# A change to a kernel

A Trainium2 kernel in raw Bass. Each change is traced through the code before it is run; then its result is given, and at the end why.

## The inputs

From the reference program:

~~~python
kernel_name = 'mk_adj_resnorm_d1_adj_r2_8d99d3'
~~~

The reference program's inputs, by name, type and shape:

~~~text
x: float32 [2048, 256]
adj: int32 [2048, 2048]
nodemask: int32 [2048]
L0_gnn_h_target: float32 [2048, 256]
L0_gnn_ln1_scale: float32 [256]
L0_gnn_ln1_bias: float32 [256]
L0_gnn_Wq: float32 [256, 256]
L0_gnn_bq: float32 [256]
L0_gnn_Wk: float32 [256, 256]
L0_gnn_bk: float32 [256]
L0_gnn_Wv: float32 [256, 256]
L0_gnn_bv: float32 [256]
L0_gnn_Wo: float32 [256, 256]
L0_gnn_bo: float32 [256]
L0_gnn_ln2_scale: float32 [256]
L0_gnn_ln2_bias: float32 [256]
L0_gnn_W1: float32 [256, 1024]
L0_gnn_W2: float32 [1024, 256]
~~~

## The kernel

This version passes the check below. Parts that the changes do not touch are left out, as marked.

~~~python
from contextlib import ExitStack
import concourse.bass as bass
from concourse import mybir
ALU = mybir.AluOpType
ACT = mybir.ActivationFunctionType
AX = mybir.AxisListType
F32 = mybir.dt.float32
BF16 = mybir.dt.bfloat16
I32 = mybir.dt.int32
U32 = mybir.dt.uint32
P = 128
EPS = 1e-5
NEG = -1e30
NO_EDGE = -1e29
TINY = 1e-30
LOWEST = -3.0e38
ds = bass.ds
def graph_attention(nc, x, adj, nodemask, h_target, ln1_scale, ln1_bias, Wq, bq, Wk, bk, Wv, bv, Wo, bo,
                    ln2_scale, ln2_bias, W1, W2, out):
    N, D = x.shape
    H = 8
    HD = D // H
    DF = W1.shape[1]
    TILES = N // P
    DK = D // P
    FK = DF // P
    CH = 512
    CT = CH // P
    CHUNKS = N // CH
    Q_SCALE = 1.0 / float(HD) ** 0.5
    G = 8
    UT = 2 * G
    UNITS = N // UT
    UPT = P // UT
    SLOTS = P // 2
    SEGS = N // CH
    SEG_PICKS = 24
    CAND = SEGS * SEG_PICKS
    KV = 2 * D
    SEL = 4
    HT = H // DK * UT
    HALF = N // 2
    HPG = 4
    GROUPS = H // HPG
    QUARTERS = 4
    LR = 4
    DENSE_UNITS = TILES * H
    ctx = ExitStack()
    with ctx:
        def sb(name, shape, dt=F32):
            return ctx.enter_context(nc.sbuf_tensor(name, shape, dt))
        def sem(name):
            return ctx.enter_context(nc.semaphore(name))
        ht_dram = nc.dram_tensor("ht_scratch", (N, D), F32).ap()
        kv_dram = nc.dram_tensor("kv_scratch", (N, KV), F32).ap()
        ctx_dram = nc.dram_tensor("ctx_scratch", (N, D), F32).ap()
# ... lines 57 to 80 left out
        keys = h_tok[:, :, :, :, :].rearrange("p r s c d -> p r (s c d)")
        cand = sb("cand", [P, 2, SEGS, SEG_PICKS])
        picks = sb("picks", [P, 2, SLOTS])
        spill = sb("spill", [P, 2, SEGS + 1])
        spill_max = sb("spill_max", [P, 1])
        spill_all = sb("spill_all", [1, 1])
        dense_flag = sb("dense_flag", [1, 1], I32)
        picks_t = sb("picks_t", [P, UNITS], I32)
        source = sb("source", [P, UNITS], I32)
        code = sb("code", [P, UNITS], I32)
        bits = sb("bits", [P, G, UNITS], I32)
        keys_iota = q_t[:, 0, :].bitcast(I32)
        slot_mask = sb("slot_mask", [P, UNITS, UT], BF16)
        arena = sb("arena", [P, 8 * N])
        work = sb("work", [P, 4 * N])
        edges = arena[:, :].bitcast(BF16).rearrange("p (t n) -> p t n", t=TILES)
        h_feat = work[:, 0:2 * DK * CH].rearrange("p (s k n) -> p s k n", s=2, k=DK)
        at = 2 * DK * CH
        wkv = work[:, at:at + DK * KV].rearrange("p (k n) -> p k n", k=DK)
        at += DK * KV
        wq_sb = work[:, at:at + DK * D].rearrange("p (k n) -> p k n", k=DK)
        at += DK * D
        ln1_bc = work[:, at:at + 2 * D].rearrange("p (w n) -> p w n", w=2)
        at += 2 * D
        bkv_bc = work[:, at:at + KV]
        at += KV
        kv_out = work[:, at:at + CT * KV].rearrange("p (r n) -> p r n", r=CT)
        at += CT * KV
        bq_col = work[:, at:at + DK]
        bq_scaled = work[:, at + DK:at + 2 * DK]
        kv_ring = arena[:, 0:UPT * KV].rearrange("p (r n) -> p r n", r=UPT)
        at = UPT * KV
        k_t = arena[:, at:at + 2 * D].rearrange("p (r k n) -> p r k n", r=2, k=DK)
        at += 2 * D
        prob = arena[:, at:at + 2 * P].rearrange("p (r n) -> p r n", r=2)
        at += 2 * P
        prob_t = arena[:, at:at + 2 * P].rearrange("p (r n) -> p r n", r=2)
        at += 2 * P
        weighed_sb = arena[:, at:at + UPT * D].rearrange("p (r n) -> p r n", r=UPT)
        at += UPT * D
        sel_sb = arena[:, at:at + 2 * D].rearrange("p (r n) -> p r n", r=2)
        q_blocks = sb("q_blocks", [P, DK, UPT, HT])
        mask_rows = sb("mask_rows", [P, UPT, H, UT], BF16)
        source_ring = sb("source_ring", [P, UPT], U32)
        row_max = sb("row_max", [P, UPT])
        neg_max = sb("neg_max", [P, UPT])
        row_sum = sb("row_sum", [P, UPT])
        row_sum_up = sb("row_sum_up", [P, UPT])
        row_recip = sb("row_recip", [P, UPT])
        logits = arena[:, 0:LR * N].rearrange("p (r n) -> p r n", r=LR)
        probs_t = arena[:, LR * N:(LR + 2) * N].rearrange("p (r s n) -> p r s n", r=2, s=TILES)
        k_rows = arena[:, LR * N:(LR + 2) * N].rearrange("p (t n) -> p t n", t=TILES)
        v_all = arena[:, (LR + 2) * N:(LR + 4) * N].rearrange("p (t n) -> p t n", t=TILES)
        kt_all = work[:, 0:DK * N].rearrange("p (k n) -> p k n", k=DK)
        q_tile = work[:, DK * N:DK * N + DK * P].rearrange("p (k n) -> p k n", k=DK)
        rowmax = sb("rowmax", [P, H, 2])
        negmax = sb("negmax", [P, H])
        sums = sb("sums", [P, H])
        recip = sb("recip", [P, HPG])
        ctx_part = sb("ctx_part", [P, HPG * P])
        ctx_sum = sb("ctx_sum", [P, HPG, HD])
        ctx_norm = sb("ctx_norm", [P, D])
        w1_sb = sb("w1_sb", [P, DK, DF])
        w2_sb = sb("w2_sb", [P, FK, D])
        wo_sb = sb("wo_sb", [P, DK, D])
        fin_bc = sb("fin_bc", [P, 3, D])
        bo_bc, scale2_bc, bias2_bc = (fin_bc[:, w, :] for w in range(3))
        gelu_t = arena[:, 0:FK * P].rearrange("p (k n) -> p k n", k=FK)
        ctx_t = arena[:, N:N + DK * P].rearrange("p (k n) -> p k n", k=DK)
        h2_t = arena[:, N + D:N + 2 * D].rearrange("p (k n) -> p k n", k=DK)
        in3 = arena[:, 2 * N:2 * N + 6 * D].rearrange("p (r w n) -> p r w n", r=2, w=3)
        h2 = arena[:, 3 * N:3 * N + 2 * D].rearrange("p (r n) -> p r n", r=2)
        res = arena[:, 4 * N:4 * N + D]
        res2 = arena[:, 4 * N + D:4 * N + 2 * D]
        y_out = arena[:, 5 * N:5 * N + 2 * D].rearrange("p (r n) -> p r n", r=2)
        bank = [ctx.enter_context(nc.psum_tensor(f"bank{i}", [P, CH], F32)) for i in range(4)]
        score = [ctx.enter_context(nc.psum_tensor(f"score{i}", [P, HALF], F32)) for i in range(2)]
        banks = [b[:, :] for b in bank] + [score[i][:, j * CH:(j + 1) * CH] for i in range(2) for j in range(2)]
        k_ps, s_ps, p_ps, o_ps, sel_ps = banks[0:2], banks[2:4], banks[4], banks[5:7], banks[7]
        turned = bank[0:2]
        ctx_ps = bank[2]
        back_ps = bank[3]
        def dram_tiles(a):
            return a.rearrange("(c t p) d -> p c t d", p=P, t=CT)
        ln_loaded = sem("ln_loaded")
        weights_loaded = sem("weights_loaded")
        x_loaded = [[sem(f"x_loaded{s}{r}") for r in range(2)] for s in range(2)]
        adj_loaded = [sem(f"adj_loaded{r}") for r in range(2)]
        const_step = sem("const_step")
        ident_ready = sem("ident_ready")
        const_ready = sem("const_ready")
        iota_ready = sem("iota_ready")
        small_step = sem("small_step")
        node_ready = sem("node_ready")
        stat_step = sem("stat_step")
        var_ready = sem("var_ready")
        rstd_ready = sem("rstd_ready")
        stat_done = sem("stat_done")
        centred = sem("centred")
        scaled = sem("scaled")
        ln1_done = sem("ln1_done")
        ht_saved = sem("ht_saved")
        edges_ready = sem("edges_ready")
        degree_ready = sem("degree_ready")
        h_turned = sem("h_turned")
        h_copied = sem("h_copied")
        kv_projected = sem("kv_projected")
        kv_ready = sem("kv_ready")
        kv_saved = [sem(f"kv_saved{r}") for r in range(CT)]
        mean_summed = sem("mean_summed")
        mean_ready = sem("mean_ready")
        q_projected = sem("q_projected")
        q_copied = sem("q_copied")
        coded = sem("coded")
        keys_ready = sem("keys_ready")
        pick_step = sem("pick_step")
        spill_turned = sem("spill_turned")
        flag_ready = sem("flag_ready")
        picks_turned = sem("picks_turned")
        mask_cleared = sem("mask_cleared")
        picks_ready = sem("picks_ready")
        source_ready = sem("source_ready")
        q_blocks_ready = sem("q_blocks_ready")
        mask_rows_ready = sem("mask_rows_ready")
        gathered = [sem(f"gathered{r}") for r in range(UPT)]
        k_turned = sem("k_turned")
        k_copied = sem("k_copied")
        scored = sem("scored")
        max_done = sem("max_done")
        neg_done = sem("neg_done")
        exp_done = sem("exp_done")
        p_turned = sem("p_turned")
        p_copied = sem("p_copied")
        weighed = sem("weighed")
        norm_step = sem("norm_step")
        o_ready = sem("o_ready")
        selected = sem("selected")
        sel_copied = sem("sel_copied")
        sel_saved = [sem(f"sel_saved{r}") for r in range(2)]
        rows_ready = sem("rows_ready")
        kt_turned = sem("kt_turned")
        kt_copied = sem("kt_copied")
        adj_again = sem("adj_again")
        mask_ready = sem("mask_ready")
        q_stacked = [sem(f"q_stacked{g}") for g in range(GROUPS)]
        scores_ready = sem("scores_ready")
        masked = sem("masked")
        negmax_ready = sem("negmax_ready")
        probs_ready = sem("probs_ready")
        quarter_turned = sem("quarter_turned")
        copied_act = sem("copied_act")
        copied_dve = sem("copied_dve")
        ctx_done = sem("ctx_done")
        ctx_copied = sem("ctx_copied")
        ctx_back = sem("ctx_back")
        ctx_step = sem("ctx_step")
        ctx_ready = sem("ctx_ready")
        ctx_saved = sem("ctx_saved")
        path_done = sem("path_done")
        weights3_loaded = sem("weights3_loaded")
        rows_loaded = [sem(f"rows_loaded{r}") for r in range(2)]
        empty_ready = sem("empty_ready")
        ctx_filled = sem("ctx_filled")
        ctxt_turned = sem("ctxt_turned")
        ctxt_copied = sem("ctxt_copied")
        attn_ready = sem("attn_ready")
        ln2_step = sem("ln2_step")
        rstd2_ready = sem("rstd2_ready")
        rstd3_ready = sem("rstd3_ready")
        h2_turned = sem("h2_turned")
        h2_copied = sem("h2_copied")
        hidden_ready = sem("hidden_ready")
        gelu_ready = sem("gelu_ready")
        ff_ready = sem("ff_ready")
        ln3_step = sem("ln3_step")
        y_saved = [sem(f"y_saved{r}") for r in range(2)]
        lone_waits = {eng.engine: sem(f"lone_waits_{n}") for n, eng in (("sp", nc.sync), ("dve", nc.vector), ("pool", nc.gpsimd))}
        block = ctx.enter_context(nc.Block())
        N_LN = 3
        N_WEIGHTS = 7
        N_WEIGHTS3 = 6
        ENGINES = 5
        ROUNDS = SEG_PICKS // 8
        SPILL_STEP = 2 * (SEGS * (2 * ROUNDS - 1) + 2 * (SLOTS // 8) - 1 + 2) + 1
        KEYS = 2 * SEGS
        def wait_alone(eng, semaphore, value):
            eng.wait_ge(semaphore, value)
            eng.sem_inc(lone_waits[eng.engine], 1)
        def is_first(t):
            return isinstance(t, int) and t == 0
        def is_last(t):
            return isinstance(t, int) and t == TILES - 1
        def read_flag(eng):
            eng.wait_ge(flag_ready, 1)
            return eng.value_load(dense_flag[0:1, 0:1], min_val=0, max_val=1)
        def tiles_loop(eng, body):
            body(0)
            with eng.Fori(1, TILES - 1) as t:
                body(t)
            body(TILES - 1)
        @block.sync
        def _(sp):
            sp.dma_start(node_i[:, :], nodemask.rearrange("(t p) -> p t", p=P),
                         allow_slow_non_contiguous=True).then_inc(ln_loaded, 16)
            for w, a in enumerate((ln1_scale, ln1_bias)):
                sp.dma_start(ln1_bc[:, w, :], a.partition_broadcast(P)).then_inc(ln_loaded, 16)
            def load_x(s, c):
                src = dram_tiles(x if s == 0 else h_target)
                sp.dma_start(h_tok[:, c % 2, s, :, :], src[:, c, :, :]).then_inc(x_loaded[s][c % 2], 16)
            def load_adj(t):
                sp.dma_start(adj_sb[:, t % 2, :], adj[t * P:(t + 1) * P, :]).then_inc(adj_loaded[t % 2], 16)
            def load_w(dst, a):
                sp.dma_start(dst, a.rearrange("(k p) n -> p k n", p=P)).then_inc(weights_loaded, 16)
            for s in range(2):
                load_x(s, 0)
            load_w(wkv[:, :, 0:D], Wk)
            load_w(wkv[:, :, D:KV], Wv)
            load_adj(0)
            load_w(wq_sb, Wq)
            sp.dma_start(bkv_bc[:, 0:D], bk.partition_broadcast(P)).then_inc(weights_loaded, 16)
            sp.dma_start(bkv_bc[:, D:KV], bv.partition_broadcast(P)).then_inc(weights_loaded, 16)
            sp.dma_start(bq_col, bq.rearrange("(k p) -> p k", p=P),
                         allow_slow_non_contiguous=True).then_inc(weights_loaded, 16)
            sp.dma_start(fin_bc[:, 0, :], bo.partition_broadcast(P)).then_inc(weights_loaded, 16)
            load_adj(1)
            for s in range(2):
                load_x(s, 1)
            def save_kv(c):
                for i in range(CT):
                    t = CT * c + i
                    sp.wait_ge(kv_ready, t + 1)
                    sp.dma_start(kv_dram[t * P:(t + 1) * P, :], kv_out[:, i, :]).then_inc(kv_saved[i], 16)
            def next_adj(t):
                if t < TILES:
                    sp.wait_ge(edges_ready, t - 1)
                    load_adj(t)
            for c in range(CHUNKS):
                next_adj(CT * c + 2)
                if c > 0:
                    save_kv(c - 1)
                next_adj(CT * c + 3)
                sp.wait_ge(ln1_done, 2 * CT * (c + 1))
                sp.dma_start(dram_tiles(ht_dram)[:, c, :, :], h_tok[:, c % 2, 1, :, :]).then_inc(ht_saved, 16)
                if c + 2 < CHUNKS:
                    for s in range(2):
                        sp.wait_ge(h_turned, 2 * c + s + 1)
                        if s == 1:
                            sp.wait_ge(ht_saved, 16 * (c + 1))
                        load_x(s, c + 2)
                next_adj(CT * c + 4)
                next_adj(CT * c + 5)
            save_kv(CHUNKS - 1)
            for dst, a in ((w1_sb, W1), (w2_sb, W2), (wo_sb, Wo)):
                sp.dma_start(dst[:, :, :], a.rearrange("(k p) n -> p k n", p=P)).then_inc(weights3_loaded, 16)
            for w, a in enumerate((bo, ln2_scale, ln2_bias)):
                if w == 0:
                    sp.wait_ge(weights_loaded, 16 * N_WEIGHTS)
                sp.dma_start(fin_bc[:, w, :], a.partition_broadcast(P)).then_inc(weights3_loaded, 16)
            flag = read_flag(sp)
            with sp.If(flag == 0):
                def save_selected(k, slot):
                    wait_alone(sp, sel_copied, k + 1)
                    for j in range(SEL):
                        sp.dma_start(ctx_dram[ds(k * SEL * UT + j * UT, UT), :],
                                     sel_sb[32 * j:32 * j + UT, slot, :]).then_inc(sel_saved[slot], 16)
                for slot in range(2):
                    sp.sem_inc(sel_saved[slot], 1)
                with sp.Fori(0, TILES) as t:
                    for slot in range(2):
                        save_selected(2 * t + slot, slot)
                for slot in range(2):
                    sp.wait_ge(sel_saved[slot], 16 * SEL * TILES + 1)
                sp.sem_inc(path_done, 1)
            with sp.Else():
                for r in range(CT):
                    sp.wait_ge(kv_saved[r], 16 * CHUNKS)
                sp.wait_ge(coded, KEYS)
                kv_rows = kv_dram.rearrange("(t p) n -> p t n", p=P)
                sp.dma_start(k_rows, kv_rows[:, :, 0:D]).then_inc(rows_ready, 16)
                sp.dma_start(v_all, kv_rows[:, :, D:KV]).then_inc(rows_ready, 16)
                sp.dma_start(adj_sb[:, 0, :], adj[0:P, :]).then_inc(adj_again, 16)
                sp.wait_ge(kv_projected, TILES)
                sp.wait_ge(q_copied, DK * CHUNKS)
                def load_q(t, g):
                    sp.dma_start(q_tile[:, g, :], q_t[:, g, ds(t * P, P)]).then_inc(q_stacked[g], 16)
                sp.wait_ge(mean_ready, 1)
                for g in range(GROUPS):
                    load_q(0, g)
                def attend(t):
                    if not is_last(t):
                        wait_alone(sp, mask_ready, t + 1)
                        sp.dma_start(adj_sb[:, 0, :], adj[ds((t + 1) * P, P), :]).then_inc(adj_again, 16)
                        for g in range(GROUPS):
                            wait_alone(sp, scores_ready, 2 * (t * H + HPG * (g + 1)))
                            load_q(t + 1, g)
                    wait_alone(sp, ctx_ready, GROUPS * (t + 1))
                    sp.dma_start(ctx_dram[ds(t * P, P), :], ctx_norm[:, :]).then_inc(ctx_saved, 16)
                with sp.Fori(0, TILES - 1) as t:
                    attend(t)
                attend(TILES - 1)
                sp.wait_ge(ctx_saved, 16 * TILES)
                sp.sem_inc(path_done, 1)
            sp.wait_ge(path_done, ENGINES)
            sp.wait_ge(ht_saved, 16 * CHUNKS)
            def load_rows(t, r):
                for w, a in enumerate((ctx_dram, ht_dram, x)):
                    sp.dma_start(in3[:, r, w, :], a[ds(t * P, P), :]).then_inc(rows_loaded[r], 16)
            def save_rows(t, r):
                wait_alone(sp, ln3_step, 6 * t + 6)
                sp.dma_start(out[ds(t * P, P), :], y_out[:, r, :]).then_inc(y_saved[r], 16)
            load_rows(0, 0)
            load_rows(1, 1)
            def finish(i, last):
                for r in range(2):
                    save_rows(2 * i + r, r)
                    if not last:
                        load_rows(2 * i + 2 + r, r)
            with sp.Fori(0, TILES // 2 - 1) as i:
                finish(i, False)
            finish(TILES // 2 - 1, True)
            for r in range(2):
                sp.wait_ge(y_saved[r], 16 * (TILES // 2))
            for r in range(CT):
                sp.wait_ge(kv_saved[r], 16 * CHUNKS)
        @block.gpsimd
        def _(pool):
            def select_step(n, out_ap, pattern, base, fill):
                pool.wait_ge(const_step, n)
                pool.affine_select(out=out_ap, in_=out_ap, compare_op=ALU.not_equal, fill=fill, base=base,
                                   pattern=pattern, channel_multiplier=1).then_inc(const_step, 1)
            pool.memset(ident[:, :], 0.0).then_inc(const_step, 1)
            select_step(1, ident[:, :], [[-1, P]], 0, 1.0)
            pool.wait_ge(const_step, 2)
            pool.memset(minus_half[:, :], -0.5).then_inc(ident_ready, 1)
            pool.wait_ge(ident_ready, 1)
            def rsqrt1(n):
                s = n % 2
                pool.wait_ge(var_ready, n + 1)
                pool.tensor_tensor(rstd[:, s, :], var_eps[:, s, :], minus_half[:, :], ALU.pow).then_inc(rstd_ready, 1)
            def scale1(c, s):
                pool.wait_ge(centred, CT * (2 * c + s + 1))
                rows = h_tok[:, c % 2, s, :, :]
                pool.tensor_tensor(rows, rows, ln1_bc[:, 0:1, :].to_broadcast([P, CT, D]), ALU.mult).then_inc(scaled, 1)
            def constants():
                pool.iota(keys_iota, pattern=[[1, N]], base=0,
                          channel_multiplier=0).then_inc(iota_ready, 1)
                pool.memset(mean_ones[:, :], 1.0 / N).then_inc(const_ready, 1)
                pool.memset(code_weights[:, :, :], 0.0).then_inc(const_step, 1)
                n = 3
                for g in range(2):
                    for b in range(G):
                        select_step(n, code_weights[:, g, P - UPT:P], [[-UT, UPT]], -(G * g + b), float(2 ** b))
                        n += 1
                pool.wait_ge(const_step, n)
                pool.memset(slot_mask[:, :, :], NEG).then_inc(mask_cleared, 1)
                pool.memset(pick_rows[:, :], 0.0).then_inc(const_ready, 1)
            for c in range(CHUNKS):
                for s in range(2):
                    rsqrt1(2 * c + s)
                for s in range(2):
                    scale1(c, s)
                if c == 0:
                    constants()
            flag = read_flag(pool)
            with pool.If(flag == 0):
                pool.wait_ge(picks_ready, 1)
                pool.wait_ge(q_copied, DK * CHUNKS)
                pool.wait_ge(coded, KEYS)
                for r in range(CT):
                    pool.wait_ge(kv_saved[r], 16 * CHUNKS)
                def fill_q(half, slot, first):
                    if not first:
                        pool.wait_ge(scored, SEL * (half - 1))
                    for k in range(DK):
                        q_units = q_t[:, k, ds(half * SEL * UT, SEL * UT)].rearrange("p (u a t) -> p u a t", u=SEL, a=1)
                        pool.tensor_tensor(
                            q_blocks[:, k, slot:slot + SEL, :].rearrange("p u (q t) -> p u q t", q=HPG),
                            q_units.to_broadcast([P, SEL, HPG, UT]),
                            quadrant[:, :].rearrange("p (a q b) -> p a q b", a=1, b=1).to_broadcast([P, SEL, HPG, UT]),
                            ALU.mult).then_inc(q_blocks_ready, 1)
                def gather(t, h):
                    u = t * UPT + h
                    if h % SEL == 0:
                        if not is_first(t):
                            pool.wait_ge(gathered[h + SEL - 1], 16 * t)
                        pool.tensor_copy(source_ring[:, h:h + SEL], source[:, ds(u, SEL)].bitcast(U32)).then_inc(
                            source_ready, 1)
                        wait_alone(pool, source_ready, 2 * t + h // SEL + 1)
                    if not is_first(t):
                        wait_alone(pool, weighed, u - UPT + 1)
                    pool.indirect_dma_start(kv_ring[:, h, :], None, kv_dram[:, :],
                                            bass.IndirectOffsetOnAxis(ap=source_ring[:, h:h + 1], axis=0)).then_inc(
                                                gathered[h], 16)
                def sparse(t):
                    for h in range(UPT):
                        gather(t, h)
                        if h == 2:
                            fill_q(2 * t + 1, SEL, is_first(t))
                        if h == 6 and not is_last(t):
                            fill_q(2 * t + 2, 0, False)
# ... lines 481 to 487 left out
            def rsqrt2(t):
                pool.wait_ge(ln2_step, 8 * t + 5)
                pool.tensor_tensor(rstd[:, 0, 0:1], var_eps[:, 0, 0:1], minus_half[:, 0:1], ALU.pow).then_inc(rstd2_ready, 1)
            def rsqrt3(t):
                pool.wait_ge(ln3_step, 6 * t + 5)
                pool.tensor_tensor(rstd[:, 1, 0:1], var_eps[:, 1, 0:1], minus_half[:, 0:1], ALU.pow).then_inc(rstd3_ready, 1)
# ... lines 494 to 501 left out
            def turn_chunk(c, s):
                pe.wait_ge(ln1_done, CT * (2 * c + s + 1))
                if c > 0:
                    pe.wait_ge(h_copied, DK * (2 * c + s - 1))
                for k in range(DK):
                    for t in range(CT):
                        mm = pe.transpose(banks[2 * s + k][:, t * P:(t + 1) * P],
                                          h_tok[:, c % 2, s, t, k * P:(k + 1) * P], ident[:, :])
                mm.then_inc(h_turned, 1)
            def sum_mean(c):
                for i in range(CT):
                    t = CT * c + i
                    pe.wait_ge(kv_ready, t + 1)
                    pe.matmul(banks[7][:, 0:D], mean_ones[:, :], kv_out[:, i, D:KV], start=(t == 0),
                              stop=(t == TILES - 1)).then_inc(mean_summed, 1)
# ... lines 517 to 526 left out
            def project_q(c):
                pe.wait_ge(h_copied, DK * (2 * c + 2))
                for m in range(DK):
                    if c > 0 or m > 0:
                        pe.wait_ge(q_copied, DK * c + m)
                    for k in range(DK):
                        mm = pe.matmul(banks[6], wq_sb[:, k, m * P:(m + 1) * P], h_feat[:, 1, k, :],
                                       start=(k == 0), stop=(k == DK - 1))
                    mm.then_inc(q_projected, 1)
# ... lines 536 to 567 left out
                def turn_k(t, v):
                    u, h = t * UPT + v, v % UPT
                    pe.wait_ge(gathered[h], 16 * (t + v // UPT + 1))
                    if not (is_first(t) and v < 2):
                        pe.wait_ge(k_copied, u - 1)
                    for k in range(DK):
                        mm = pe.transpose(k_ps[v % 2][:, k * P:(k + 1) * P], kv_ring[:, h, k * P:(k + 1) * P], ident[:, :])
                    mm.then_inc(k_turned, 1)
# ... lines 576 to 589 left out
                def turn_p(t, v):
                    u = t * UPT + v
                    pe.wait_ge(exp_done, u + 1)
                    if not (is_first(t) and v == 0):
                        pe.wait_ge(p_copied, u)
                    pe.transpose(p_ps[:, 0:P], prob[:, v % 2, :], ident[:, :]).then_inc(p_turned, 1)
                def weigh(t, v):
                    u, h = t * UPT + v, v % UPT
                    pe.wait_ge(p_copied, u + 1)
                    if not (is_first(t) and v < 2):
                        pe.wait_ge(o_ready, u - 1)
                    pe.matmul(o_ps[v % 2][:, 0:D], prob_t[:, v % 2, :], kv_ring[:, h, D:KV], start=True,
                              stop=True).then_inc(weighed, 1)
# ... lines 603 to 682 left out
                def turn_back(n, first):
                    pe.wait_ge(ctx_copied, n + 1)
                    if not first:
                        pe.wait_ge(ctx_step, 2 * n - 1)
                    for i in range(HPG):
                        mm = pe.transpose(back_ps[:, i * P:(i + 1) * P], ctx_part[:, i * P:(i + 1) * P], ident[:, :])
                    mm.then_inc(ctx_back, 1)
                def attend(t):
                    first = isinstance(t, int) and t == 0
                    last = isinstance(t, int) and t == TILES - 1
                    for h in range(H):
                        hs, ts = (h + 3) % H, t + (h + 3) // H
                        hw, tw = (h - 1) % H, t + (h - 1) // H
                        more = not (last and h + 3 >= H)
                        before = not (first and h == 0)
                        turn_quarter(t, h, 0, first and h == 0)
                        if before:
                            weigh_half(tw, hw, 0, first)
                        turn_quarter(t, h, 1, first and h == 0)
                        if more:
                            score_half(ts, hs, 0, False)
                        turn_quarter(t, h, 2, first and h == 0)
                        if before:
                            weigh_half(tw, hw, 1, first)
                        turn_quarter(t, h, 3, first and h == 0)
                        if more:
                            score_half(ts, hs, 1, False)
                        if h == 5:
                            turn_back(GROUPS * t, first)
                        if h == 1 and not first:
                            turn_back(GROUPS * t - 1, False)
# ... lines 714 to 741 left out
            def turn_h2(t, r, first):
                pe.wait_ge(ln2_step, 8 * t + 8)
                if not first:
                    pe.wait_ge(h2_copied, t)
                for k in range(DK):
                    mm = pe.transpose(ctx_ps[:, k * P:(k + 1) * P], h2[:, r, k * P:(k + 1) * P], ident[:, :])
                mm.then_inc(h2_turned, 1)
# ... lines 749 to 758 left out
            def mlp_out(t):
                pe.wait_ge(gelu_ready, 2 * t + 2)
                if not is_first(t):
                    pe.wait_ge(ln3_step, 6 * t - 5)
                for f in range(FK):
                    mm = pe.matmul(back_ps[:, 0:D], gelu_t[:, f, :], w2_sb[:, f, :], start=(f == 0), stop=(f == FK - 1))
                mm.then_inc(ff_ready, 1)
# ... lines 766 to 782 left out
        def _(act):
            def copy_chunk(c, s):
                act.wait_ge(h_turned, 2 * c + s + 1)
                if c > 0:
                    act.wait_ge(kv_projected if s == 0 else q_projected, (CT if s == 0 else DK) * c)
                for k in range(DK):
                    act.copy(h_feat[:, s, k, :], banks[2 * s + k]).then_inc(h_copied, 1)
            def count_edges(t):
                act.wait_ge(edges_ready, t + 1)
                if t > 0:
                    act.wait_ge(degree_ready, t)
                act.activation(mask_sb[:, :], edges[:, t, :], ACT.Identity, bias=0.0, scale=1.0,
                               accum_out=degree[:, t:t + 1]).then_inc(degree_ready, 1)
            def copy_q(c):
                for m in range(DK):
                    act.wait_ge(q_projected, DK * c + m + 1)
                    act.activation(q_t[:, m, c * CH:(c + 1) * CH], banks[6], ACT.Identity, bias=bq_scaled[:, m:m + 1],
                                   scale=Q_SCALE).then_inc(q_copied, 1)
# ... lines 801 to 812 left out
                def spread_mask(half, slot, first):
                    if not first:
                        act.wait_ge(scored, SEL * (half - 1))
                    src = slot_mask[:, ds(half * SEL, SEL), :].rearrange("p u (a t) -> p u a t", a=1)
                    act.copy(mask_rows[:, slot:slot + SEL, :, :],
                             src.to_broadcast([P, SEL, H, UT])).then_inc(mask_rows_ready, 1)
                def copy_k(t, v):
                    u = t * UPT + v
                    act.wait_ge(k_turned, u + 1)
                    if not (is_first(t) and v < 2):
                        act.wait_ge(scored, u - 1)
                    act.copy(k_t[:, v % 2, :, :].rearrange("p k n -> p (k n)"), k_ps[v % 2][:, 0:D]).then_inc(k_copied, 1)
                def exponential(t, v):
                    u, h = t * UPT + v, v % UPT
                    act.wait_ge(neg_done, u + 1)
                    if not (is_first(t) and v < 2):
                        act.wait_ge(p_turned, u - 1)
                    act.activation(prob[:, v % 2, :], s_ps[v % 2][:, 0:P], ACT.Exp, bias=neg_max[:, h:h + 1], scale=1.0,
                                   accum_out=row_sum[:, h:h + 1]).then_inc(exp_done, 1)
                def copy_selected(t, slot):
                    k = 2 * t + slot
                    act.wait_ge(selected, k + 1)
                    if not is_first(t):
                        act.wait_ge(sel_saved[slot], 16 * SEL * t + 1)
                    act.copy(sel_sb[:, slot, :], sel_ps[:, 0:D]).then_inc(sel_copied, 1)
# ... lines 838 to 866 left out
                def exponential(t, h, first):
                    act.wait_ge(negmax_ready, t * H + h + 1)
                    if not first and h % HPG == 0:
                        act.wait_ge(ctx_ready, GROUPS * (t - 1) + h // HPG + 1)
                    act.activation(logits[:, h % LR, :], logits[:, h % LR, :], ACT.Exp, bias=negmax[:, h:h + 1], scale=1.0,
                                   accum_out=sums[:, h:h + 1]).then_inc(probs_ready, 1)
                def copy_quarter(t, h, q, free):
                    u = t * H + h
                    act.wait_ge(quarter_turned, QUARTERS * u + q + 1)
                    if q == 0 and not free:
                        act.wait_ge(ctx_done, u - 1)
                    act.copy(probs_t[:, h % 2, 4 * q:4 * q + 4, :].rearrange("p a b -> p (a b)"),
                             turned[q % 2][:, :]).then_inc(copied_act, 1)
                def copy_ctx(n, units, first):
                    act.wait_ge(ctx_done, units)
                    if not first:
                        act.wait_ge(ctx_back, n)
                    act.copy(ctx_part[:, :], ctx_ps[:, :]).then_inc(ctx_copied, 1)
                def attend(t):
                    first = isinstance(t, int) and t == 0
                    last = isinstance(t, int) and t == TILES - 1
                    for h in range(H):
                        copy_quarter(t, h, 0, first and h < 2)
                        if not (last and h + 1 == H):
                            exponential(t + (h + 1) // H, (h + 1) % H, first and h + 1 < H)
                        copy_quarter(t, h, 2, True)
                        if h == 4:
                            copy_ctx(GROUPS * t, t * H + HPG, first)
                        if h == 0 and not first:
                            copy_ctx(GROUPS * t - 1, t * H, False)
# ... lines 897 to 905 left out
            def copy_ctxt(t, first):
                act.wait_ge(ctxt_turned, t + 1)
                if not first:
                    act.wait_ge(attn_ready, t)
                act.copy(ctx_t, turned[0][:, 0:D].rearrange("p (k n) -> p k n", k=DK)).then_inc(ctxt_copied, 1)
            def copy_h2(t, first):
                act.wait_ge(h2_turned, t + 1)
                if not first:
                    act.wait_ge(hidden_ready, 2 * t)
                act.copy(h2_t, ctx_ps[:, 0:D].rearrange("p (k n) -> p k n", k=DK)).then_inc(h2_copied, 1)
            def gelu(t, half, first):
                act.wait_ge(hidden_ready, 2 * t + half + 1)
                if not first:
                    act.wait_ge(ff_ready, t)
                act.activation(gelu_t[:, 4 * half:4 * half + 4, :].rearrange("p a b -> p (a b)"),
                               score[0][:, half * CH:(half + 1) * CH], ACT.Gelu_apprx_tanh).then_inc(gelu_ready, 1)
            copy_ctxt(0, True)
            copy_h2(0, True)
            def finish(t, first, last):
                gelu(t, 0, first)
                gelu(t, 1, first)
                if not last:
                    copy_ctxt(t + 1, False)
                    copy_h2(t + 1, False)
# ... lines 930 to 934 left out
        def _(dve):
# ... lines 936 to 941 left out
            dve.wait_ge(small_step, 3)
            dve.tensor_copy(head_block[:, :].rearrange("p (h d) -> p h d", h=H),
                            head_sel[:, :].rearrange("p (h a) -> p h a", a=1).to_broadcast([P, H, HD])).then_inc(
                                small_step, 1)
            dve.wait_ge(ln_loaded, 16 * N_LN)
            dve.tensor_scalar(node[:, :], node_i[:, :], 1.0, None, ALU.is_equal).then_inc(node_ready, 1)
            dve.wait_ge(node_ready, 1)
            def ln1_stats(c, s):
                base = 2 * CT * (2 * c + s)
                dve.wait_ge(x_loaded[s][c % 2], 16 * (c // 2 + 1))
                for i in range(CT):
                    dve.bn_stats(stats[:, s, i, :], h_tok[:, c % 2, s, i, :]).then_inc(stat_step, 1)
                dve.wait_ge(stat_step, base + CT)
                if c > 0:
                    dve.wait_ge(centred, 2 * CT * c)
                for i in range(CT):
                    dve.bn_aggr(moments[:, s, i, :], stats[:, s, i, :]).then_inc(stat_step, 1)
                dve.wait_ge(stat_step, base + 2 * CT)
                dve.tensor_scalar(var_eps[:, s, :], moments[:, s, :, 1], EPS, None, ALU.add).then_inc(var_ready, 1)
            def ln1_centre(c, s):
                dve.wait_ge(rstd_ready, 2 * c + s + 1)
                dve.tensor_tensor(node_rstd[:, s, :], rstd[:, s, :], node[:, CT * c:CT * (c + 1)], ALU.mult).then_inc(
                    stat_done, 1)
                dve.wait_ge(stat_done, 2 * c + s + 1)
                for i in range(CT):
                    row = h_tok[:, c % 2, s, i, :]
                    dve.tensor_scalar(row, row, moments[:, s, i, 0:1], node_rstd[:, s, i:i + 1], ALU.subtract,
                                      ALU.mult).then_inc(centred, 1)
            def ln1_bias_add(c, s):
                dve.wait_ge(scaled, 2 * c + s + 1)
                for i in range(CT):
                    row = h_tok[:, c % 2, s, i, :]
                    dve.scalar_tensor_tensor(out=row, in0=ln1_bc[:, 1, :], scalar=node[:, CT * c + i:CT * c + i + 1],
                                             in1=row, op0=ALU.mult, op1=ALU.add).then_inc(ln1_done, 1)
            def find_edges(t):
                dve.wait_ge(adj_loaded[t % 2], 16 * (t // 2 + 1))
                dve.tensor_scalar(edges[:, t, :], adj_sb[:, t % 2, :], 0.0, None, ALU.not_equal).then_inc(edges_ready, 1)
            def add_kv_bias(t):
                dve.wait_ge(kv_projected, t + 1)
                if t >= CT:
                    dve.wait_ge(mean_summed, t - CT + 1)
                    dve.wait_ge(kv_saved[t % CT], 16 * (t // CT))
                dve.tensor_tensor(kv_out[:, t % CT, :], banks[4 + t % 2], bkv_bc, ALU.add).then_inc(kv_ready, 1)
            for c in range(CHUNKS):
                for s in range(2):
                    ln1_stats(c, s)
                if c == 0:
                    find_edges(0)
                    dve.wait_ge(weights_loaded, 16 * N_WEIGHTS)
                    dve.tensor_scalar(bq_scaled, bq_col, Q_SCALE, None, ALU.mult).then_inc(node_ready, 1)
                    find_edges(1)
                else:
                    for i in range(CT):
                        add_kv_bias(CT * (c - 1) + i)
                        if i % 2 == 1:
                            find_edges(CT * c + i // 2)
                for s in range(2):
                    ln1_centre(c, s)
                if c == 0:
                    dve.wait_ge(iota_ready, 1)
                    dve.tensor_copy(iota[:, :], keys_iota).then_inc(node_ready, 1)
                    dve.wait_ge(const_ready, 2)
                    dve.tensor_reduce(pick_rows[:, 0:UT], ident[:, :].rearrange("p (h t) -> p t h", h=H), AX.X,
                                      ALU.add).then_inc(small_step, 1)
                find_edges(CT * c + 2)
                find_edges(CT * c + 3)
                for s in range(2):
                    ln1_bias_add(c, s)
            for i in range(CT):
                add_kv_bias(CT * (CHUNKS - 1) + i)
            step = 0
            def picked(ins):
                nonlocal step
                step += 1
                return ins.then_inc(pick_step, 1)
            dve.wait_ge(h_turned, 2 * CHUNKS)
            dve.wait_ge(ht_saved, 16 * CHUNKS)
            for g in range(2):
                for n in range(SEGS):
                    dve.wait_ge(coded, SEGS * g + n + 1)
                    dve.scalar_tensor_tensor(out=keys[:, g, n * CH:(n + 1) * CH], in0=banks[(SEGS * g + n) % 2],
                                             scalar=float(N), in1=iota[:, n * CH:(n + 1) * CH], op0=ALU.mult,
                                             op1=ALU.add).then_inc(keys_ready, 1)
                dve.wait_ge(keys_ready, SEGS * (g + 1))
                for r in range(SEG_PICKS // 8):
                    top = [cand[:, g, n, 8 * r:8 * r + 8] for n in range(SEGS)]
                    seg = [keys[:, g, n * CH:(n + 1) * CH] for n in range(SEGS)]
                    for n in range(SEGS):
                        picked(dve.max(top[n], seg[n]))
                    dve.wait_ge(pick_step, step)
                    if 8 * (r + 1) < SEG_PICKS:
                        for n in range(SEGS):
                            picked(dve.match_replace(seg[n], top[n], seg[n], -1.0))
                        dve.wait_ge(pick_step, step)
                picked(dve.tensor_copy(spill[:, g, 0:SEGS], cand[:, g, :, SEG_PICKS - 1]))
                dve.wait_ge(pick_step, step)
                flat = cand[:, g, :, :].rearrange("p a b -> p (a b)")
                for r in range(SLOTS // 8):
                    picked(dve.max(picks[:, g, 8 * r:8 * r + 8], flat))
                    dve.wait_ge(pick_step, step)
                    if r + 1 < SLOTS // 8:
                        picked(dve.match_replace(flat, picks[:, g, 8 * r:8 * r + 8], flat, -1.0))
                        dve.wait_ge(pick_step, step)
                picked(dve.tensor_copy(spill[:, g, SEGS:SEGS + 1], picks[:, g, SLOTS - 1:SLOTS]))
            dve.wait_ge(pick_step, step)
            picked(dve.tensor_reduce(spill_max[:, :], spill[:, :, :], AX.XY, ALU.max))
            assert step == SPILL_STEP
            dve.wait_ge(spill_turned, 1)
            picked(dve.tensor_reduce(spill_all[:, :], banks[2][0:1, 0:P], AX.X, ALU.max))
            dve.wait_ge(pick_step, step)
            dve.tensor_scalar(dense_flag[:, :], spill_all[:, :], float(N), None, ALU.is_ge).then_inc(flag_ready, 1)
            dve.wait_ge(picks_turned, 1)
            picked(dve.tensor_copy(picks_t[:, :], banks[3][:, 0:P]))
            dve.wait_ge(pick_step, step)
            picked(dve.tensor_scalar(source[:, :], picks_t[:, :], N - 1, None, ALU.bitwise_and))
            picked(dve.tensor_scalar(code[:, :], picks_t[:, :], N.bit_length() - 1, None, ALU.logical_shift_right))
            dve.wait_ge(pick_step, step)
            for b in range(G):
                picked(dve.tensor_scalar(bits[:, b, :], code[:, :], b, 1, ALU.logical_shift_right, ALU.bitwise_and))
            dve.wait_ge(pick_step, step)
            dve.wait_ge(mask_cleared, 1)
            for g in range(2):
                rows = slice(SLOTS * g, SLOTS * (g + 1))
                picked(dve.tensor_scalar(slot_mask[rows, :, G * g:G * (g + 1)], bits[rows, :, :].rearrange("p b u -> p u b"),
                                         -NEG, NEG, ALU.mult, ALU.add))
            dve.wait_ge(mean_summed, TILES)
            picked(dve.tensor_copy(mean_v[:, :], banks[7][:, 0:D]))
            dve.wait_ge(degree_ready, TILES)
            picked(dve.tensor_scalar(empty[:, :], degree[:, :], 0.0, None, ALU.is_equal))
            dve.wait_ge(pick_step, step)
            dve.sem_inc(picks_ready, 1)
            flag = read_flag(dve)
            with dve.If(flag == 0):
                def row_maxima(t, v):
                    u, h = t * UPT + v, v % UPT
                    dve.wait_ge(scored, u + 1)
                    dve.tensor_reduce(row_max[:, h:h + 1], s_ps[v % 2][:, 0:P], AX.X, ALU.max).then_inc(max_done, 1)
                    dve.wait_ge(max_done, u + 1)
                    dve.tensor_scalar(neg_max[:, h:h + 1], row_max[:, h:h + 1], NO_EDGE, -1.0, ALU.max,
                                      ALU.mult).then_inc(neg_done, 1)
                def copy_p(t, v):
                    u = t * UPT + v
                    dve.wait_ge(p_turned, u + 1)
                    if not (is_first(t) and v < 2):
                        dve.wait_ge(weighed, u - 1)
                    dve.tensor_copy(prob_t[:, v % 2, :], p_ps[:, 0:P]).then_inc(p_copied, 1)
                def normalise(t, v):
                    u, h = t * UPT + v, v % UPT
                    dve.tensor_scalar(row_sum_up[:, h:h + 1], row_sum[:, h:h + 1], TINY, None, ALU.max).then_inc(
                        norm_step, 1)
                    dve.wait_ge(norm_step, 2 * u + 1)
                    dve.reciprocal(row_recip[:, h:h + 1], row_sum_up[:, h:h + 1]).then_inc(norm_step, 1)
                    if v % SEL == 0 and not is_first(t):
                        dve.wait_ge(selected, 2 * (t - 1) + v // SEL + 1)
                    dve.wait_ge(norm_step, 2 * u + 2)
                    dve.wait_ge(weighed, u + 1)
                    dve.scalar_tensor_tensor(out=weighed_sb[:, h, :], in0=o_ps[v % 2][:, 0:D], scalar=row_recip[:, h:h + 1],
                                             in1=head_block[:, :], op0=ALU.mult, op1=ALU.mult).then_inc(o_ready, 1)
                def sparse(t):
                    for h in range(UPT):
                        copy_p(t, h)
                        if h > 0:
                            normalise(t, h - 1)
                        elif not is_first(t):
                            normalise(t - 1, UPT - 1)
                        if not (is_last(t) and h + 2 >= UPT):
                            row_maxima(t + (h + 2) // UPT, (h + 2) % UPT)
                row_maxima(0, 0)
                row_maxima(0, 1)
                tiles_loop(dve, sparse)
                normalise(TILES - 1, UPT - 1)
                dve.wait_ge(o_ready, UNITS)
                dve.sem_inc(path_done, 1)
            with dve.Else():
                def make_mask(t, first):
                    dve.wait_ge(adj_again, 16 * (t + 1))
                    if not first:
                        dve.wait_ge(masked, 2 * t * H)
                    dve.tensor_scalar(mask_sb[:, :], adj_sb[:, 0, :], 0.0, NEG, ALU.is_equal, ALU.mult).then_inc(mask_ready, 1)
                    dve.wait_ge(mask_ready, t + 1)
                def mask_half(t, h, half, free):
                    u = t * H + h
                    if half == 0 and not free:
                        dve.wait_ge(quarter_turned, QUARTERS * (u - LR + 1))
                    if half == 1:
                        dve.wait_ge(masked, 2 * u + 1)
                    wait_alone(dve, scores_ready, 2 * u + half + 1)
                    start = LOWEST if half == 0 else rowmax[:, h, 0:1]
                    dve.tensor_tensor_reduce(logits[:, h % LR, half * HALF:(half + 1) * HALF], score[half][:, :],
                                             mask_sb[:, half * HALF:(half + 1) * HALF], 1.0, start, ALU.add, ALU.max,
                                             rowmax[:, h, half:half + 1]).then_inc(masked, 1)
                def negate(t, h):
                    dve.wait_ge(masked, 2 * (t * H + h) + 2)
                    dve.tensor_scalar(negmax[:, h:h + 1], rowmax[:, h, 1:2], -1.0, None, ALU.mult).then_inc(negmax_ready, 1)
                def copy_quarter(t, h, q, free):
                    u = t * H + h
                    dve.wait_ge(quarter_turned, QUARTERS * u + q + 1)
                    if q == 1 and not free:
                        dve.wait_ge(ctx_done, u - 1)
                    dve.tensor_copy(probs_t[:, h % 2, 4 * q:4 * q + 4, :].rearrange("p a b -> p (a b)"),
                                    turned[q % 2][:, :]).then_inc(copied_dve, 1)
                def normalise(n, g, saved):
                    if saved is not None:
                        dve.wait_ge(ctx_saved, saved)
                    dve.wait_ge(ctx_back, n + 1)
                    dve.tensor_reduce(ctx_sum[:, :, :], back_ps[:, :].rearrange("p (h j d) -> p h d j", h=HPG, j=HPG), AX.X,
                                      ALU.add).then_inc(ctx_step, 1)
                    dve.reciprocal(recip[:, :], sums[:, g * HPG:(g + 1) * HPG]).then_inc(ctx_step, 1)
                    dve.wait_ge(ctx_step, 2 * n + 2)
                    for i in range(HPG):
                        last = dve.tensor_scalar(ctx_norm[:, (g * HPG + i) * HD:(g * HPG + i + 1) * HD], ctx_sum[:, i, :],
                                                 recip[:, i:i + 1], None, ALU.mult)
                    last.then_inc(ctx_ready, 1)
                def attend(t):
                    first = isinstance(t, int) and t == 0
                    last = isinstance(t, int) and t == TILES - 1
                    for h in range(H):
                        hm, tm = (h + 2) % H, t + (h + 2) // H
                        more = not (last and h + 2 >= H)
                        free = first and h + 2 < LR
                        if more:
                            if hm == 0:
                                make_mask(tm, False)
                            mask_half(tm, hm, 0, free)
                        copy_quarter(t, h, 1, first and h < 2)
                        if more:
                            mask_half(tm, hm, 1, free)
                            negate(tm, hm)
                        copy_quarter(t, h, 3, True)
                        if h == 5:
                            normalise(GROUPS * t, 0, None if first else 16 * t)
                        if h == 1 and not first:
                            normalise(GROUPS * t - 1, 1, None)
                make_mask(0, True)
                for h in range(2):
# ... lines 1177 to 1182 left out
                attend(TILES - 1)
                normalise(GROUPS * TILES - 1, 1, None)
                dve.wait_ge(ctx_ready, GROUPS * TILES)
                dve.memset(empty[:, :], 0.0).then_inc(empty_ready, 1)
# ... lines 1187 to 1190 left out
            def fill_ctx(t, r, n):
                dve.wait_ge(rows_loaded[r], 48 * n)
                dve.scalar_tensor_tensor(out=in3[:, r, 0, :], in0=mean_v[:, :], scalar=empty[:, ds(t, 1)],
                                         in1=in3[:, r, 0, :], op0=ALU.mult, op1=ALU.add).then_inc(ctx_filled, 1)
            def row_stats(src, slot, step, base):
                dve.wait_ge(step, base)
                dve.bn_stats(stats[:, slot, 0, :], src).then_inc(step, 1)
                wait_alone(dve, step, base + 1)
                dve.bn_aggr(moments[:, slot, 0, :], stats[:, slot, 0, :]).then_inc(step, 1)
                dve.wait_ge(step, base + 2)
                dve.tensor_scalar(var_eps[:, slot, 0:1], moments[:, slot, 0, 1:2], EPS, None, ALU.add).then_inc(step, 1)
            def ln2(t, r, first):
                base = 8 * t
# ... lines 1204 to 1221 left out
            def ln3(t, r, n):
# ... lines 1223 to 1230 left out
                dve.wait_ge(rstd3_ready, t + 1)
                if n is not None:
                    dve.wait_ge(y_saved[r], 16 * n)
                dve.tensor_scalar(y_out[:, r, :], res2, moments[:, 1, 0, 0:1], rstd[:, 1, 0:1], ALU.subtract,
# ... lines 1235 to 1238 left out
            def finish(i, last):
                first = isinstance(i, int) and i == 0
                for r in range(2):
                    t = 2 * i + r
                    if not (last and r == 1):
                        ln2(t + 1, 1 - r, False)
                    ln3(t, r, None if first else i)
                    if not last:
                        fill_ctx(t + 2, r, i + 2)
# ... lines 1248 to 1251 left out
_INS = ["x", "adj", "nodemask", "L0_gnn_h_target", "L0_gnn_ln1_scale", "L0_gnn_ln1_bias", "L0_gnn_Wq", "L0_gnn_bq",
        "L0_gnn_Wk", "L0_gnn_bk", "L0_gnn_Wv", "L0_gnn_bv", "L0_gnn_Wo", "L0_gnn_bo", "L0_gnn_ln2_scale",
        "L0_gnn_ln2_bias", "L0_gnn_W1", "L0_gnn_W2"]
def kernel(**inputs):
# ... lines 1256 to 1261 left out
    for name in _INS:
        a = _np.ascontiguousarray(inputs[name])
        arrays[f"in_{name}_dram"] = a
        args.append(nc.dram_tensor(f"in_{name}_dram", a.shape, _mybir.dt.from_np(a.dtype), kind="ExternalInput").ap())
    shape = inputs["x"].shape
    args.append(nc.dram_tensor("out_0_dram", shape, _mybir.dt.float32, kind="ExternalOutput").ap())
# ... lines 1268 to 1271 left out
~~~

## The check

Each version is built for the chip and then run in the instruction-level simulator with its race detector on. The run must end, and the outputs must be finite and agree with the reference within bounds. A version can fail by a data race, a semaphore race, a deadlock, NaN or inf, wrong values, a read of memory that it has not written, or a refusal by the build. The simulator fills memory that was never written with NaN and refuses most reads of bytes that still belong to an earlier tile.

## Change 1, to the kernel above

~~~diff
--- before.py
+++ after.py
@@ -355,6 +355,7 @@
                 for r in range(CT):
                     sp.wait_ge(kv_saved[r], 16 * CHUNKS)
                 sp.wait_ge(coded, KEYS)
+                sp.wait_ge(degree_ready, TILES)
                 kv_rows = kv_dram.rearrange("(t p) n -> p t n", p=P)
                 sp.dma_start(k_rows, kv_rows[:, :, 0:D]).then_inc(rows_ready, 16)
                 sp.dma_start(v_all, kv_rows[:, :, D:KV]).then_inc(rows_ready, 16)
@@ -1049,7 +1050,7 @@
             dve.wait_ge(spill_turned, 1)
             picked(dve.tensor_reduce(spill_all[:, :], banks[2][0:1, 0:P], AX.X, ALU.max))
             dve.wait_ge(pick_step, step)
-            dve.tensor_scalar(dense_flag[:, :], spill_all[:, :], float(N), None, ALU.is_ge).then_inc(flag_ready, 1)
+            dve.tensor_scalar(dense_flag[:, :], spill_all[:, :], 0.0, None, ALU.is_ge).then_inc(flag_ready, 1)
             dve.wait_ge(picks_turned, 1)
             picked(dve.tensor_copy(picks_t[:, :], banks[3][:, 0:P]))
             dve.wait_ge(pick_step, step)
~~~

### Trace

1. Hunk one adds `sp.wait_ge(degree_ready, TILES)` to SP's `Else` arm, before the two DMAs into `k_rows` and `v_all` (arena) and the DMA into `adj_sb[:, 0, :]`. Hunk two changes the scalar of the `dense_flag` comparison from `float(N)` to 0.0; it touches `spill_all`, `dense_flag` and `flag_ready`.

2. Sizes. Edges fill the arena: TILES*N bf16 equals 8*N fp32, so TILES = 16 and N = 2048. `load_q` indexes `q_t[:, g]` for two groups, so DK = 2, D = 256 and KV = 512.

3. What value does the flag take? Keys are code*2048 + iota, never negative. Each segment has 512 keys and the 24th pick is a real key. The 64th of 96 candidates is real too; -1.0 replaces only picked entries. The maximum is therefore at least 0, and `is_ge` 0.0 gives 1 always. The immediate is a legal fp32. Every arm tested as `flag == 0` is skipped and the dense arm runs.

4. Can the new wait hang? Only `count_edges` on ScalarE increments `degree_ready`, once per tile, to 16. DVE already waits for 16 before its own `read_flag`, so the count is reached outside the dense arm. SP has by then issued all adj loads and kv saves. It closes.

5. Does the DMA into the arena hit readers of `edges`? `k_rows` is floats 8192..12287 and `v_all` 12288..16383, inside `edges`. The code matmuls are covered by `coded` = KEYS = 8, ScalarE's reads by the new wait. ScalarE waited on `edges_ready` for tile 15, so DVE's last edge write and its last read of `adj_sb` are covered as well. Logits at 0..8191 are written by DVE after its own waits on `coded` and `degree_ready`.

6. Does work memory collide? `kt_all` is 0..4095: `h_feat`, `wkv`, `wq_sb`, `ln1_bc`. `q_tile` is 4096..4351, in `bkv_bc`; its last reader is `add_kv_bias(15)`, and SP waits `kv_saved`, which follows `kv_ready` 16. The source `q_t` is covered by `q_copied` = 8. The writers of `kt_all` are in lines left out.

7. Mask turnover: `make_mask(0)` waits adj_again 16 and raises mask_ready to 1; SP then loads row tile 1. `make_mask(1)` is met at t=0, h=6, after adj_again 32 and masked 16. For tile 15 the values are 256 and 240. SP loads exactly 16 row tiles. Balanced.

8. Logits ring: unit u=4 waits quarter_turned 4, all of unit 0. Unit 127 waits 496, all of unit 123. Rewriting `negmax[:, h]` eight units later is ordered by that same chain through `probs_ready`. The second half waits masked 2u+1 before reading its start value.

9. Could `sums` and `ctx_ready` deadlock? exponential(1,0) is issued at tile 0, h=7 and waits ctx_ready 1, which DVE gives at tile 0, h=5. exponential(1,4), issued at tile 1, h=3, waits 2, given at tile 1, h=1. For tile 15 these are 29 and 30. No circle.

10. `ctx_norm`: at t=1, h=5 DVE waits ctx_saved 16. SP saves tile 0 after ctx_ready 2, reached at t=1, h=1. The last save follows ctx_ready 32, and SP waits ctx_saved 256 before reading `ctx_dram`.

11. `turn_back(n)` waits ctx_step 2n-1, the reduction of group n-1; `normalise` waits 2n+2 before reading `ctx_sum` and `recip`. Both increments come from DVE, and the Trainium skill's TensorE page gives matmuls program order, so the increment on the last transpose covers all four.

12. Are dense values equal to the reference? A row without edges has logits that round to -1e30 throughout, minus its maximum gives 0, and the softmax is uniform: the mean. DVE then clears `empty`, so `fill_ctx` adds nothing twice. Other rows get exp of about -1e30, zero. Sums are at least 1, so no NaN.

13. Bank reuse: `score` covers banks 4 to 7, and bank 7 feeds `mean_v`. Which wait on TensorE guards its first score, and who raises `mean_ready`, lies in left-out parts (`score_half`, the TensorE and ScalarE dense starts). The Pool dense arm is unseen too. Nothing printed contradicts them.

14. Forecast: the sparse path is replaced by the complete dense one, which computes the same attention. The riskiest new access is the DMA into `k_rows` and `v_all` over edges, closed by `sp.wait_ge(degree_ready, TILES)` with `coded`. No printed fault was found; the remaining risk is in unseen dense lines.

Verdict before the run: it passes the check (chance of passing: 77 in 100).

### Result

The version deadlocked.

~~~text
DeadlockException: Deadlock detected!
simulate(): machine quiescent with 50 timeline(s) still parked — deadlock:
  core 0 I-1681: parked on SemWait { wait: SyncWait { sync_type: semaphore, id: 175, ant_name: Some("q_stacked0"), wait_mode: sem_ge_imm, wait_value: Some(16), wait_reg: None }, receive_overhead_ns: 29 }
  core 0 I-260: parked on SemWait { wait: SyncWait { sync_type: semaphore, id: 133, ant_name: Some("mean_ready"), wait_mode: sem_ge_imm, wait_value: Some(1), wait_reg: None }, receive_overhead_ns: 0 }
  core 0 I-3635: parked on SemWait { wait: SyncWait { sync_type: semaphore, id: 179, ant_name: Some("negmax_ready"), wait_mode: sem_ge_imm, wait_value: Some(1), wait_reg: None }, receive_overhead_ns: 8 }
[cut]
~~~

## Trying a fix

The second parked line is instruction I-260 waiting for `mean_ready` to reach 1. The only printed wait of that kind is SP's `sp.wait_ge(mean_ready, 1)` in its `Else` arm, ahead of `load_q(0, g)`. No printed line increments `mean_ready`, so `load_q` is never issued. `q_stacked0` stays below 16 (I-1681, likely TensorE), no scores follow, and `negmax_ready` stays below 1 (I-3635, ScalarE's first `exponential`). The 0.0 in the flag comparison exposed this by selecting the dense arm. A repair can report that DVE has copied bank 7 into `mean_v`, since `score[1]` reuses that bank and may rely on `q_stacked` for the order. DVE's `pick_step` wait before `picks_ready` covers that copy. Incrementing there keeps SP's guard and serves any unseen waiter, which deleting the wait would not.

~~~diff
--- before.py
+++ after.py
@@ -1072,4 +1072,5 @@
             dve.wait_ge(pick_step, step)
             dve.sem_inc(picks_ready, 1)
+            dve.sem_inc(mean_ready, 1)
             flag = read_flag(dve)
             with dve.If(flag == 0):
~~~

DVE reaches the increment before either arm, after its copy of bank 7 is complete, so SP can issue both query loads and TensorE can score. The increment waits for nothing in the dense arm, so no circle is added. The main risk is a second fault in dense lines that never ran before, several of them left out. Chance of passing: 77 in 100.

The patched version passed the check.

The run confirms that an increment of `mean_ready` ends the hang and that no second fault shows in the dense arm (not run on a chip). The patch cures the hang. The first q loads now also wait for DVE's `mean_v` copy, an order that their own bytes do not need. That TensorE's scores rely on it was a guess at left-out lines. Deleting the wait is another place to mend.

## Why change 1 failed

The rule, that a wait needs an increment which some engine can reach, comes from the code and the message. What protected these lines before the change was the flag: with `float(N)` the check's inputs likely took the sparse arm, so SP never met the wait. It guards none of SP's own bytes: `q_t` is covered by `q_copied`, and `q_tile`, which lies in `bkv_bc`, by `kv_saved`. A chip would hang too (not run); the Trainium skill's page on debugging hangs names unsatisfiable semaphore waits as a cause.

The trace in hindsight. Step 13 went wrong. It asked "who raises `mean_ready`", put the answer in left-out parts, and passed on with "Nothing printed contradicts them". It assumed a producer without searching. The printed code gave strong signs: before the patch the name appears only at its declaration and at SP's wait, and DVE's copy into `mean_v` increments `pick_step` through `picked(...)`, followed by `dve.sem_inc(picks_ready, 1)`. The mean's writer thus signals under other names. Whether a left-out line holds an increment that the hang kept out of reach cannot be read here; the message shows only that none had come.

Step 4 tested only the added wait for a hang, though hunk two newly activates every wait of the dense arm. Steps 7 to 10 balanced later counts without first establishing that SP gets past `mean_ready`; the patched version's pass agrees with them once it does. Step 9's "No circle" does not cover a wait whose increment never comes. Step 14's "complete dense one" was unsupported, and its "the remaining risk is in unseen dense lines" was false: the wait that hung is printed in SP's dense arm. Step 3's flag value agrees with the result.

To carry over. When a changed condition makes a formerly skipped arm run, list each semaphore that the arm waits on and find its increment by name. For one with none printed, look at what the supposed producer signals instead.
